# A change to a kernel

A Trainium2 kernel in raw Bass. Each change is traced through the code before it is run; then its result is given, and at the end why.

## The inputs

From the reference program:

~~~python
kernel_name = 'mk_gnn_resnorm_d4_gnn_r32_3bca52'
~~~

The reference program's inputs, by name, type and shape:

~~~text
x: float32 [3125, 128]
src: int32 [100000]
dst: int32 [100000]
edge_attr_16: float32 [100000, 16]
edge_attr_32: float32 [100000, 32]
edge_type_9: int32 [100000]
L0_gnn_Wl1: float32 [128, 128]
L0_gnn_bl1: float32 [128]
L0_gnn_Wr1: float32 [128, 128]
L0_gnn_Wl2: float32 [128, 128]
L0_gnn_bl2: float32 [128]
L0_gnn_Wr2: float32 [128, 128]
L1_gnn_W_msg: float32 [128, 128]
L1_gnn_b_msg: float32 [128]
L1_gnn_edge_embed: float32 [9, 128]
L1_gnn_W_ih: float32 [384, 128]
L1_gnn_W_hh: float32 [384, 128]
L1_gnn_b_ih: float32 [384]
L1_gnn_b_hh: float32 [384]
L2_gnn_vn_emb: float32 [1, 128]
L2_gnn_conv_edge_w: float32 [3, 16, 128]
L2_gnn_conv_edge_b: float32 [3, 128]
L2_gnn_conv_w1: float32 [3, 128, 256]
L2_gnn_conv_b1: float32 [3, 256]
L2_gnn_conv_w2: float32 [3, 256, 128]
L2_gnn_conv_b2: float32 [3, 128]
L2_gnn_bn_gamma: float32 [3, 128]
L2_gnn_bn_beta: float32 [3, 128]
L2_gnn_vn_w1: float32 [2, 128, 256]
L2_gnn_vn_b1: float32 [2, 256]
L2_gnn_vn_g1: float32 [2, 256]
L2_gnn_vn_be1: float32 [2, 256]
L2_gnn_vn_w2: float32 [2, 256, 128]
L2_gnn_vn_b2: float32 [2, 128]
L2_gnn_vn_g2: float32 [2, 128]
L2_gnn_vn_be2: float32 [2, 128]
L3_gnn_Wl0: float32 [128, 128]
L3_gnn_bl0: float32 [128]
L3_gnn_Wr0: float32 [128, 128]
L3_gnn_br0: float32 [128]
L3_gnn_We0: float32 [32, 128]
L3_gnn_att0: float32 [4, 32]
L3_gnn_b0: float32 [128]
L3_gnn_g0: float32 [128]
L3_gnn_be0: float32 [128]
L3_gnn_Wl1: float32 [128, 128]
L3_gnn_bl1: float32 [128]
L3_gnn_Wr1: float32 [128, 128]
L3_gnn_br1: float32 [128]
L3_gnn_We1: float32 [32, 128]
L3_gnn_att1: float32 [4, 32]
L3_gnn_b1: float32 [128]
L3_gnn_g1: float32 [128]
L3_gnn_be1: float32 [128]
L3_gnn_Wl2: float32 [128, 128]
L3_gnn_bl2: float32 [128]
L3_gnn_Wr2: float32 [128, 128]
L3_gnn_br2: float32 [128]
L3_gnn_We2: float32 [32, 128]
L3_gnn_att2: float32 [1, 128]
L3_gnn_b2: float32 [128]
L3_gnn_g2: float32 [128]
L3_gnn_be2: float32 [128]
~~~

## The kernel

This version passes the check below. Parts that the changes do not touch are left out, as marked.

~~~python
import concourse.bass as bass
from concourse import mybir
from contextlib import ExitStack
F32, I32 = mybir.dt.float32, mybir.dt.int32
ALU, ACT, AX = mybir.AluOpType, mybir.ActivationFunctionType, mybir.AxisListType
P = 128
D = 128
N, E = 3125, 100000
TILES = -(-N // P)
NP = TILES * P
CH = 4
GE = CH * P
GROUPS = -(-E // GE)
CHUNKS = GROUPS * CH
EP = GROUPS * GE
STEPS = GROUPS + TILES - 1
RING = 8
PEEL = 12
NSG = STEPS + 4
NSP = STEPS + 12
BF16, F16 = mybir.dt.bfloat16, mybir.dt.float16
TYPES = 9
CROWS = GROUPS // 2
BIG = 1e30
EPS = 1e-5
INV = (1.0 + EPS) ** -0.5
# ... lines 27 to 32 stand in the diff
BANKS = len(BLOCKS)
assert (STEPS - PEEL) % (2 * RING) == 0 and NSG % (2 * RING) == 0 and CHUNKS % CROWS == 0
VEC_COLS = ["L2_gnn_vn_emb", "L2_gnn_conv_b1", "L2_gnn_conv_b2", "L2_gnn_bn_gamma", "L2_gnn_bn_beta", "L2_gnn_vn_b1",
            "L2_gnn_vn_g1", "L2_gnn_vn_be1", "L2_gnn_vn_b2", "L2_gnn_vn_g2", "L2_gnn_vn_be2", "L1_gnn_b_ih", "L1_gnn_b_hh",
            "L3_gnn_g0", "L3_gnn_be0", "L3_gnn_g1", "L3_gnn_be1"]
VEC_ROWS = (["L0_gnn_bl1", "L0_gnn_bl2", "L3_gnn_g2", "L3_gnn_be2"]
            + [f"L3_gnn_{v}{l}" for l in range(3) for v in ("bl", "br", "att", "b")])
def stages():
    whole = lambda *names: [(*n, False) for n in names]
    pieces = lambda *names: [(*n, True) for n in names]
    def norm(name):
# ... lines 44 to 50 left out
    for l in (1, 2):
        yield from whole(("dve", f"sage {l} edges"))
# ... lines 53 to 57 left out
    yield from whole(("dve", "gru edges"))
# ... lines 59 to 64 left out
    for l in range(3):
        yield from pieces(("pe", f"gin {l} rows"), ("act", f"gin {l} rows out"))
        yield from whole(("dve", f"gin {l} edges"))
# ... lines 68 to 76 left out
    for l in range(3):
        yield from pieces(("pe", f"gat {l} transpose"), ("act", f"gat {l} transposed"), ("pe", f"gat {l} left"),
                          ("dve", f"gat {l} left out"), ("pe", f"gat {l} right"), ("dve", f"gat {l} right out"),
                          ("act", f"gat {l} right part 0"), ("dve", f"gat {l} right rest 1"),
                          ("act", f"gat {l} right part 1"), ("dve", f"gat {l} right rest 2"),
                          ("act", f"gat {l} right part 2"))
        yield from whole(("dve", f"gat {l} edges"))
        yield from norm(f"gat {l}")
    yield from pieces(("dve", "gat 2 affine"), ("act", "gat 2 relu"))
# ... lines 86 to 90 left out
def build(nc, a, out):
    ctx = ExitStack()
    with ctx:
# ... lines 94 to 113 left out
        ident = sb("ident", [P, P])
# ... lines 115 to 120 left out
        ends, endi, past_g = hr[:, 2000:2000 + GROUPS], hr[0:TILES - 1, 2200:2200 + GROUPS].bitcast(I32), \
            hr[:, 2400:2400 + GROUPS]
# ... lines 123 to 129 left out
        step_i = sb("step_i", [1, 3 * NSP], I32)
        tile_i, need_i, slot_i = (step_i[:, k * NSP:(k + 1) * NSP] for k in range(3))
        group_i = sb("group_i", [1, NSP], I32)
        idx_in = xr[:, 0:3 * CHUNKS].bitcast(I32).rearrange("p (k c) -> p k c", k=3)
        packed = w1[:, 0:GROUPS * 16]
# ... lines 135 to 139 left out
        taken_g = sb("taken_g", [1, GROUPS])
        taken_i = sb("taken_i", [1, GROUPS], I32)
# ... lines 142 to 146 left out
        Gall = arena[:, 0:RING * CH * D]
        G = [Gall[:, i * CH * D:(i + 1) * CH * D] for i in range(RING)]
# ... lines 149 to 164 left out
        OHTB = [spare[i // 2][:, i % 2 * 256:(i % 2 + 1) * 256].bitcast(BF16) for i in range(RING)]
        OHB = [spare[RING // 2 + i // 2][:, i % 2 * 256:(i % 2 + 1) * 256].bitcast(BF16) for i in range(RING)]
        msg, lk = spare[RING:RING + 2], spare[RING + 2:RING + 4]
# ... lines 168 to 170 left out
        score = [sb(f"score{i}", [P, 16]) for i in range(4)]
# ... lines 172 to 198 left out
        ps = ctx.enter_context(nc.psum_tensor("ps", [P, 4096], F32))
        def bank(i, n=512, p=P):
            return ps[0:p, 512 * i:512 * i + n]
# ... lines 202 to 205 left out
        pen_rows = nc.dram_tensor("penalty_rows", (GROUPS * 16, P), F32, kind="Internal").ap()
# ... lines 207 to 234 left out
        before = dict(rows=0, listed=0, gathered=[0] * RING)
        def sems(name, *kinds, rows=0):
            d = {k: sem(f"{name}_{k}") for k in ("onehot", "scattered", "added", *kinds)}
            d["gathered"], d["gathered before"] = gathered, list(before["gathered"])
            used = [-(-(GROUPS - q) // RING) for q in range(RING)]
            d["landed"], d["passes before"] = groups_landed, len(EDGES)
            before["gathered"] = [b + 16 * CH * k for b, k in zip(before["gathered"], used)]
            d["listed"], d["listed before"] = lists_made, before["listed"]
            before["listed"] += GROUPS // 2 + 1
            if rows:
                d["edge_data"], d["rows"], d["rows before"] = edge_rows_in, rows, before["rows"]
                before["rows"] += 16 * rows * NSG // RING
            EDGES.append(name)
            return d
# ... lines 249 to 255 stand in the diff
               for l in range(3)]
        ALL = [*GIN, *GAT]
        HEADS = [4, 4, 1]
        def begin(eng, name):
            if TURNS[name]:
                eng.wait_ge(turn, TURNS[name])
            if PIECES[name]:
                for p in range(len(COLS)):
                    eng.wait_ge(piece[p], PIECES[name])
        def by_piece(eng, name):
            assert (name, True) in [s[1:] for s in ORDER]
            eng.wait_ge(turn, TURNS[name])
            for p, (c, w) in enumerate(COLS):
                if PIECES[name]:
                    eng.wait_ge(piece[p], PIECES[name])
                yield p, slice(c, c + w), range(c // P, (c + w) // P)
        STORES = 16 * 4
        PASS_TABLES = (*[f"gin {l} edges" for l in range(3)],
                       *[f"gat {l} edges" for l in range(3)])
        IN_TABLE = {name: STORES + 16 * len(COLS) * (k + 1) for k, name in enumerate(PASS_TABLES)}
        block = ctx.enter_context(nc.Block())
        def held(eng, semaphore, value):
            if not (isinstance(value, int) and value < 1):
                eng.wait_ge(semaphore, value)
        def on(s):
            return not isinstance(s, int) or s >= 0
        def walk(eng, body, ahead=0, rounds=1, each_turn=None):
            for s in range(-ahead, PEEL):
                body(s, s % RING)
            span = rounds * RING
            with eng.Fori(0, (STEPS - PEEL) // span) as j:
                if each_turn:
                    each_turn()
                for k in range(PEEL, PEEL + span):
                    body(j * span + k, k % RING)
        def rows_landed(s, u, S):
            n = S["rows"]
            return (s - u) * (16 * n // RING) + (16 * n + S["rows before"])
        def columns_of(b):
            return slice(BLOCKS[b][0] * P, (BLOCKS[b][-1] + 1) * P)
        @block.sync
        def _(sp):
            sp.dma_start(src_g[:, 0:CHUNKS], a["src_cols"]).then_inc(lists_in, 16)
            sp.dma_start(endi[:, :], a["dst_ends"].to_broadcast([TILES - 1, GROUPS])).then_inc(lists_in, 16)
# ... lines 300 to 312 left out
            def store_turned(s, u):
                row = s * P if isinstance(s, int) else sp.snap(s * P)
                held(sp, onehots_copied, s + 1)
                sp.dma_start(onehots16[bass.ds(row, P), :], turned16[u % 2]).then_inc(onehots_stored[u % 2], 16)
            def edge_rows(S, l_at, depth, parts, then=None):
                sp.wait_ge(stored, IN_TABLE[l_at])
                def load(s, u):
                    g = sp.value_load(group_i[0:1, bass.ds(s, 1)], min_val=0, max_val=GROUPS - 1)
                    held(sp, S["projected"], s - depth + 1)
                    if "scanned" in S:
                        held(sp, S["scanned"], s - depth + 1)
# ... lines 324 to 342 left out
            begin(sp, "sage 1 edges")
# ... lines 344 to 356 left out
            for k, name in enumerate(SUMS):
                begin(sp, name)
                for t in range(TILES):
                    i = k * TILES + t
                    held(sp, summed_up, TILES + i - len(ADJ) + 1 if i >= len(ADJ) else 0)
                    sp.dma_start(ADJ[i % len(ADJ)], adjacency_t[t * P:(t + 1) * P, :]).then_inc(counts_in[i % len(ADJ)], 16)
            for l in range(3):
                store(f"gin {l} rows out", hr, table)
                def gin_parts(g, u, s, l=l):
                    sp.dma_start(ea1[u % 4][0:64, :], a["ea16"][bass.ds(g * 64, 64), :]).then_inc(GIN[l]["edge_data"][u], 16)
# ... lines 367 to 369 left out
                edge_rows(GIN[l], f"gin {l} edges", 4, gin_parts, turned_parts if l == 0 else None)
# ... lines 371 to 375 left out
            for l in range(3):
                store(f"gat {l} left out", hr, table)
                H = HEADS[l]
                begin(sp, f"gat {l} edges")
# ... lines 380 to 382 left out
                def gat_parts(g, u, s, l=l, H=H):
                    sp.dma_start(ea4[u][:, :], a["ea32"][bass.ds(g * P, P), :]).then_inc(GAT[l]["edge_data"][u], 16)
                    sp.dma_start(pn[u][0:CH * H, :],
                                 pen_rows[bass.ds(g * 16, CH * H), :]).then_inc(GAT[l]["edge_data"][u], 16)
                    sp.dma_start(OHTB[u], onehots16[bass.ds(s * P, P), :]).then_inc(GAT[l]["edge_data"][u], 16)
                edge_rows(GAT[l], f"gat {l} edges", 4, gat_parts)
# ... lines 389 to 396 left out
            sp.wait_ge(stored, IN_TABLE["gat 2 edges"] + 16 * len(COLS))
        @block.gpsimd
        def _(pool):
# ... lines 400 to 427 left out
            def order_fields(s):
                g = pool.value_load(group_i[0:1, bass.ds(s, 1)], min_val=0, max_val=GROUPS - 1)
                pool.tensor_copy(fields[:, bass.ds(s * 16, 16)], packed[:, bass.ds(g * 16, 16)]).then_inc(fcopy, 1)
# ... lines 431 to 436 left out
            for S, name in zip(ALL, EDGES):
                pool.wait_ge(stored, IN_TABLE[name])
                def list_rows(k, slot, S=S):
                    pool.tensor_copy(idx8[slot][:, :], src_g[:, bass.ds(k * 2 * CH, 2 * CH)]).then_inc(S["listed"], 1)
# ... lines 441 to 447 left out
                def announce(k, slot, part, S=S):
# ... lines 449 to 451 left out
                    pool.sem_inc(S["landed"], 1)
                def fetch_groups(k, slot, S=S, list_rows=list_rows, fetch_rows=fetch_rows, announce=announce):
                    given_back = S["weighted"] if "weighted" in S else S["projected"]
# ... lines 455 to 458 left out
                    if reused:
                        if slot % 4 == 0:
                            pool.reg_load(taken, taken_i[0:1, bass.ds(k * 2 - RING, RING)])
                        for part in range(2):
                            pool.reg_alu(done[part], taken[slot % 4 * 2 + part], 1, ALU.max)
                        pool.wait_ge(given_back, pool.snap(done[0], min_val=1, max_val=STEPS))
                        pool.sem_inc(pairs_begun, 1)
                    pool.wait_ge(S["listed"], k + (1 + S["listed before"]))
# ... lines 467 to 471 left out
                    if reused:
                        pool.wait_ge(given_back, pool.snap(done[1], min_val=1, max_val=STEPS))
                        pool.sem_inc(pairs_begun, 1)
                    fetch_rows(slot, range(CH, 2 * CH))
                pairs, fetch = GROUPS // 2, fetch_groups
# ... lines 477 to 483 left out
                pool.wait_ge(S["listed"], pairs + 1 + S["listed before"])
# ... lines 485 to 487 left out
        def _(act):
# ... lines 489 to 505 left out
            def order_fields(s):
                g = act.value_load(group_i[0:1, bass.ds(s, 1)], min_val=0, max_val=GROUPS - 1)
                act.copy(fields[:, bass.ds(s * 16, 16)], packed[:, bass.ds(g * 16, 16)]).then_inc(fcopy, 1)
# ... lines 509 to 514 left out
            for t in range(TILES):
                steps = STEPS
                if t < TILES - 1:
                    steps = act.value_load(steps_to_end[t:t + 1, 0:1], min_val=1, max_val=STEPS)
                held(act, counts_out[t % 2], FLUSH * (t // 2))
                for b in range(PARTS):
                    cs = columns_of(b) if b < BANKS else slice(NP, COUNTED)
                    counted = ps[:, cs] if b < BANKS else bank(BANKS, TYPES + 1)
# ... lines 523 to 529 left out
            begin(act, "sage 1 edges")
# ... lines 531 to 552 left out
            out_of_psum("gru transposed", ht, ACT.Identity, bias=vn[:, 0:1])
            for l in range(3):
                out_of_psum(f"gin {l} rows out", hr)
                S = GIN[l]
                begin(act, f"gin {l} edges")
                def rectify(s, u, S=S):
                    act.wait_ge(S["projected"], s + 1)
                    held(act, S["scattered"], s - RING + 1)
                    act.activation(rows[u], bank(2 + u % 2), ACT.Relu).then_inc(S["rectified"], 1)
                def copy_turned(s, u):
                    act.wait_ge(onehots_turned, s + 1)
                    held(act, onehots_stored[u % 2], (s - u % 2) * 8)
                    act.copy(turned16[u % 2], bank(4 + u % 2)).then_inc(onehots_copied, 1)
                def body(s, u, rectify=rectify, copies=l == 0):
                    rectify(s + 1, (u + 1) % RING)
                    if copies and on(s - 1):
                        copy_turned(s - 1, u - 1)
                rectify(0, 0)
                walk(act, body, rounds=13)
# ... lines 572 to 575 left out
                if l < 2:
                    stage(f"gin {l} virtual up out")
                    for k in range(2):
                        v = act.activation(vm[:, k:k + 1], ps[:, 512 * k:512 * k + 1], ACT.Relu,
                                           scale=vs1[:, 2 * l + k:2 * l + k + 1], bias=vb1[:, 2 * l + k:2 * l + k + 1])
                    v.then_inc(turn, 1)
                    stage(f"gin {l} virtual down out")
                    act.activation(vt[:, :], ps[:, 0:1], ACT.Relu, scale=vs2[:, l:l + 1],
# ... lines 584 to 587 left out
                out_of_psum(f"gin {l} down out", w1, ACT.Relu if l < 2 else ACT.Identity,
                            scale=bnv[:, 2 * l:2 * l + 1], bias=bnv[:, 2 * l + 1:2 * l + 2])
            root_of("gin norm root")
            tile_of = [act.alloc_register(f"tile_of_step{u}") for u in range(RING)]
            for l in range(3):
                H = HEADS[l]
                C = D // H
                S = GAT[l]
                if l == 0:
                    out_of_psum("gat 0 transposed", ht)
                else:
                    out_of_psum(f"gat {l} transposed", ht, ACT.Relu, scale=W[f"col_L3_gnn_g{l - 1}"][:, 0:1],
                                bias=W[f"col_L3_gnn_be{l - 1}"][:, 0:1])
                for k in range(3):
                    for p, cs, ts in pieces(f"gat {l} right part {k}"):
                        act.copy(right_parts[:, k, ts.start:ts.stop],
# ... lines 604 to 609 stand in the diff
                    at = act.snap(tile_of[u], min_val=0, max_val=TILES - 1) * (H * (C + 1))
                    held(act, S["added"], s)
                    act.wait_ge(S["scale"], s + 1)
                    for h in range(H):
# ... lines 614 to 620 stand in the diff
                        act.wait_ge(S["max_drop"], s + 1)
                        act.activation(scl[u % 2][:, 0:H], mdif[u % 2][:, 0:H], ACT.Exp).then_inc(S["scale"], 1)
                        act.wait_ge(S["delta"], s + 1)
                        act.activation(fall[:, 0:KH], delta[:, 0:KH], ACT.Relu, scale=-1.0).then_inc(S["fall"], 1)
                        act.wait_ge(S["fall"], s + 1)
                        wt = WT[u % 2][:, 0:KH * (C + 1)].rearrange("p (k c) -> p k c", c=C + 1)
                        act.activation(bank(0, KH), fall[:, 0:KH], ACT.Exp, scale=-1.0)
                        act.activation(wt[:, :, C], fall[:, 0:KH], ACT.Exp, scale=-1.0).then_inc(S["weight"], 1)
                    held(act, S["onehot"], s + AHEAD)
                    for c in range(CH):
                        act.activation(far[:, c * P:(c + 1) * P], iota_d[:, :], ACT.Abs, scale=-1.0,
                                       bias=dloc[:, bass.ds((s + AHEAD) * CH + c, 1)]).then_inc(S["far"], 1)
                    act.wait_ge(S["far"], (s + AHEAD + 1) * CH)
                    held(act, S["scattered"], s)
                    act.activation(OHB[(u + AHEAD) % RING], far, ACT.Relu, scale=-1.0, bias=1.0)
                    act.activation(OH[(u + AHEAD) % RING][:, :], far, ACT.Relu, scale=-1.0,
                                   bias=1.0).then_inc(S["onehot"], 1)
                walk(act, body, AHEAD, rounds=13)
                rescale(STEPS - 1, (STEPS - 1) % RING)
                root_of(f"gat {l} norm root")
            for p, cs, _ in pieces("gat 2 relu"):
# ... lines 642 to 644 left out
        def _(pe):
# ... lines 646 to 651 left out
            def transpose_all(name, x):
                for p, _, ts in pieces(name):
                    for t in ts:
                        m = pe.transpose(ps[:, t * P:(t + 1) * P], x[:, t * P:(t + 1) * P], ident[:, :])
# ... lines 656 to 666 left out
            def scatter(s, u, S):
                if not (isinstance(s, int) and s < 2):
                    pe.wait_ge(S["added"], s - 1)
                for c in range(CH):
                    m = pe.matmul(bank(u % 2, P), rows[u][:, c * D:(c + 1) * D], OH[u][:, c * P:(c + 1) * P],
# ... lines 672 to 674 left out
            pe.matmul(bank(1, GROUPS, 1), ones[0:TILES - 1, 0:1], past_g[0:TILES - 1, :], start=True, stop=True)
            pe.matmul(bank(0, NSP), ones[0:TILES - 1, :], past[0:TILES - 1, :], start=True, stop=True).then_inc(turn, 1)
            begin(pe, "adjacency")
            def count_edges(s, u):
                t = pe.value_load(tile_i[0:1, bass.ds(s, 1)], min_val=0, max_val=TILES - 1)
                pe.wait_ge(edge_onehots, s + 1)
                for b in range(PARTS):
                    pe.wait_ge(bank_copied, t * PARTS + (b + 1))
                    for c in range(CH):
                        to = ps[:, columns_of(b)] if b < BANKS else bank(BANKS, TYPES + 1)
# ... lines 685 to 694 left out
            for t in range(TILES):
                m = pe.transpose(ps[0:TYPES + 1, t * P:(t + 1) * P],
                                 types_of_tile[:, t * (TYPES + 1):(t + 1) * (TYPES + 1)], ident[:, :])
            m.then_inc(turn, 1)
            begin(pe, "sage 1 edges")
            def turn_tile(t):
                if t == 0:
                    pe.wait_ge(counts_in[0], 16)
                for b in range(BANKS):
# ... lines 704 to 707 left out
                    for j in BLOCKS[b]:
                        m = pe.transpose(ps[:, j * P:(j + 1) * P], counted[:, j * P:(j + 1) * P], ident[:, :])
# ... lines 710 to 716 left out
            for t in range(TILES):
# ... lines 718 to 720 left out
                held(pe, sums_out, t)
                sum_tile(bank(BANKS, P), res, by_source[t % 2])
            def sum_rows(name, x):
                begin(pe, name)
                for t in range(TILES):
# ... lines 726 to 728 left out
                    sum_tile(bank(i % 4, P), x, ADJ[i % len(ADJ)])
            for l in (1, 2):
                if l == 2:
                    sum_rows("sage 2 edges", hr)
# ... lines 733 to 735 left out
            sum_rows("gru edges", res)
# ... lines 737 to 744 left out
            need_of, slot_of = ([pe.alloc_register(f"{what}_of_step{u}") for u in range(RING)] for what in ("need", "slot"))
            need = pe.alloc_register("need_of_this_step")
            for l in range(3):
                transpose_all(f"gin {l} rows", ht)
                S = GIN[l]
                begin(pe, f"gin {l} edges")
                def load_steps(s, u):
                    if u % CH == 0:
                        pe.reg_load([of[u + k] for of in (need_of, slot_of) for k in range(CH)],
                                    step_i[0:1, NSP:3 * NSP].rearrange("p (k s) -> p k s", k=2)[:, :, bass.ds(s, CH)])
                def project(s, u, S=S, l=l):
# ... lines 756 to 758 left out
                    pe.matmul(bank(2 + u % 2), ea1[u % 4][:, :], W["L2_conv_edge"][:, l * CH * D:(l + 1) * CH * D],
                              start=True, stop=False)
                def add_rows(s, u, S=S):
                    at = pe.snap(slot_of[u], min_val=0, max_val=(RING - 1) * CH * D)
                    pe.reg_alu(need, need_of[u], 1, ALU.max)
                    pe.wait_ge(S["landed"], pe.snap(need, min_val=1, max_val=GROUPS) + S["passes before"] * GROUPS)
                    pe.matmul(bank(2 + u % 2), ident[:, :], Gall[:, bass.ds(at, CH * D)], start=False,
                              stop=True).then_inc(S["projected"], 1)
                load_steps(0, 0)
                project(0, 0)
                add_rows(0, 0)
                def body(s, u, S=S, load_steps=load_steps, project=project, add_rows=add_rows, turns=l == 0):
                    load_steps(s + 1, (u + 1) % RING)
                    project(s + 1, (u + 1) % RING)
                    pe.wait_ge(S["onehot"], s + 1)
                    pe.wait_ge(S["rectified"], s + 1)
                    scatter(s, u, S).then_inc(S["scattered"], 1)
                    add_rows(s + 1, (u + 1) % RING)
                    if turns:
                        held(pe, onehots_copied, s - 1)
                        for c in range(CH):
                            m = pe.transpose(bank(4 + u % 2)[:, c * P:(c + 1) * P], OH[u][:, c * P:(c + 1) * P], ident[:, :])
                        m.then_inc(onehots_turned, 1)
                walk(pe, body, rounds=13)
# ... lines 783 to 799 left out
            tile_of = [pe.alloc_register(f"tile_of_step{u}") for u in range(RING)]
            for l in range(3):
                H = HEADS[l]
                C = D // H
                KH = CH * H
                S = GAT[l]
                transpose_all(f"gat {l} transpose", res if l == 0 else w1)
                rows_of(f"gat {l} left", ht, W[f"L3_gnn_Wl{l}"][:, :])
                rows_of(f"gat {l} right", ht, W[f"L3_gnn_Wr{l}"][:, :])
                begin(pe, f"gat {l} edges")
                term = [bank(1), bank(2)]
                score_t, scan_back, sums = bank(3, P, KH), bank(4, KH + CH), bank(7, H * (C + 1))
                SR, Y = CH * (H + 1), 2 * H + 1
                found = bank(5, 3 * CH * Y).rearrange("p (c k y) -> p c k y", c=CH, k=3)
                in_parts = parts[:, 0:3 * (SR + H)].bitcast(BF16).rearrange("p (k x half) -> p k x half", k=3,
# ... lines 815 to 831 stand in the diff
                    for c in range(CH):
                        m = pe.matmul(sums, OH[u][:, c * P:(c + 1) * P],
                                      WT[u % 2][:, c * H * (C + 1):(c + 1) * H * (C + 1)],
                                      start=(c == 0), stop=(c == CH - 1))
                    m.then_inc(S["scattered"], 1)
                def look_up(s, u, S=S, H=H, SR=SR, Y=Y, found=found, in_parts=in_parts):
                    pe.wait_ge(S["onehot"], s + 1)
                    pe.wait_ge(S["parts"], s * 4 + 3)
                    held(pe, S["joined"], s)
                    for c in range(CH):
                        m = pe.matmul(found[:, c, :, 0:H + 1], OHB[u][:, c * P:(c + 1) * P],
                                      in_parts[:, :, c * (H + 1):(c + 1) * (H + 1)], start=True, stop=True)
                    if on(s - 1):
                        for c in range(CH):
                            m = pe.matmul(found[:, c, :, H + 1:Y], OHTB[(u - 1) % RING][:, c * P:(c + 1) * P],
                                          in_parts[:, :, SR:SR + H], start=True, stop=True)
                    m.then_inc(S["looked_up"], 1)
                def body(s, u, S=S, KH=KH, project=project, sum_weighted=sum_weighted, look_up=look_up):
                    if on(s + 1):
                        look_up(s + 1, (u + 1) % RING)
                    if on(s - 1):
                        sum_weighted(s - 1, (u - 1) % RING)
                    if on(s + 2):
                        pe.wait_ge(S["scanned"], s + 3)
                        pe.matmul(scan_back, scanned[0:KH + CH, :], ident[0:KH + CH, 0:KH + CH], start=True,
                                  stop=True).then_inc(S["scan_back"], 1)
                    if on(s + 4):
                        project(s + 4, (u + 4) % RING)
                    if on(s + 3):
                        pe.wait_ge(S["score"], s + 4)
                        pe.transpose(score_t, score[(u + 3) % 4][:, 0:KH], ident[:, :]).then_inc(S["score_t"], 1)
                walk(pe, body, AHEAD, rounds=13)
                sum_weighted(STEPS - 1, (STEPS - 1) % RING)
        @block.vector
        def _(dve):
# ... lines 867 to 889 left out
            def norm_out(name, dst, x):
                for p, _, ts in pieces(name):
                    link(dve.reciprocal(rstd[:, ts.start:ts.stop], root[:, ts.start:ts.stop]))
                    for t in ts:
                        ins = dve.tensor_scalar(dst[:, t * D:(t + 1) * D], x[:, t * D:(t + 1) * D], st[:, t, 0:1],
                                                rstd[:, t:t + 1], ALU.subtract, ALU.mult)
                    ins.then_inc(piece[p], 1)
            targets = bank(7, P)
            def one_hot(s, u, S):
                dve.tensor_tensor(OH[u][:, :].rearrange("p (c d) -> p c d", d=P),
                                  dloc[:, bass.ds(s * CH, CH)][:, :, None].to_broadcast([P, CH, P]),
                                  targets[:, None, :].to_broadcast([P, CH, P]), ALU.is_equal).then_inc(S["onehot"], 1)
            def finish(S):
                dve.wait_ge(S["landed"], GROUPS * (1 + S["passes before"]))
# ... lines 904 to 914 left out
            link(dve.tensor_scalar(past_g[0:TILES - 1, :], iota_s[0:TILES - 1, 0:GROUPS], gl[0:TILES - 1, 0:1], None,
# ... lines 916 to 921 left out
            link(dve.tensor_copy(tstep[:, :], bank(0, NSP)))
            link(dve.tensor_tensor(gstep[:, :], iota_s[:, :], tstep[:, :], ALU.subtract))
            link(dve.tensor_scalar(gstep[:, :], gstep[:, :], float(GROUPS - 1), None, ALU.min))
            link(dve.tensor_copy(tile_i[0:1, :], tstep[0:1, :]))
# ... lines 926 to 930 left out
            link(dve.tensor_tensor(taken_g[:, :], bank(1, GROUPS, 1), iota_s[0:1, 0:GROUPS], ALU.add))
# ... lines 932 to 943 left out
            def order_fields(s):
                g = dve.value_load(group_i[0:1, bass.ds(s, 1)], min_val=0, max_val=GROUPS - 1)
                dve.tensor_copy(fields[:, bass.ds(s * 16, 16)], packed[:, bass.ds(g * 16, 16)]).then_inc(fcopy, 1)
# ... lines 947 to 954 left out
            link(dve.tensor_scalar(stays[:, 0:NSP - 1], stays[:, 0:NSP - 1], 0.5, 4 * BIG, ALU.subtract, ALU.mult))
            link(dve.tensor_scalar(tstep[:, :], tstep[:, :], float(P), None, ALU.mult))
# ... lines 957 to 962 left out
            link(dve.tensor_scalar(pv[:, :, 1:P], pv[:, :, 1:P], 1.0, BIG, ALU.subtract, ALU.mult))
# ... lines 964 to 966 left out
            for l in range(3):
                link(dve.tensor_scalar(bnv[:, 2 * l:2 * l + 1], V["bn_gamma"][:, l:l + 1], INV, None, ALU.mult))
                link(dve.tensor_tensor(bnv[:, 2 * l + 1:2 * l + 2], V["conv_b2"][:, l:l + 1], bnv[:, 2 * l:2 * l + 1],
                                       ALU.mult))
                link(dve.tensor_tensor(bnv[:, 2 * l + 1:2 * l + 2], bnv[:, 2 * l + 1:2 * l + 2],
                                       V["bn_beta"][:, l:l + 1], ALU.add))
            for scale, bias, g, b, be in ((vs1, vb1, "vn_g1", "vn_b1", "vn_be1"), (vs2, vb2, "vn_g2", "vn_b2", "vn_be2")):
                link(dve.tensor_scalar(scale[:, :], V[g][:, :], INV, None, ALU.mult))
                link(dve.tensor_tensor(bias[:, :], V[b][:, :], scale[:, :], ALU.mult))
# ... lines 976 to 980 left out
            def edge_onehots_of(s, u):
                held(dve, bank_counted, s * PARTS)
                dve.tensor_tensor(TARGETS[u % 2].rearrange("p (c d) -> p c d", d=P),
                                  dloc[:, bass.ds(s * CH, CH)][:, :, None].to_broadcast([P, CH, P]),
                                  iota_d[:, None, :].to_broadcast([P, CH, P]), ALU.is_equal)
                dve.tensor_tensor(TOHB[u % 2][:, :, 0:TYPES],
                                  fields[:, bass.ds(s * 16 + 12, CH)][:, :, None].to_broadcast([P, CH, TYPES]),
                                  iota_t[:, None, :].to_broadcast([P, CH, TYPES]), ALU.is_equal)
                for c in range(CH):
                    m = dve.tensor_scalar(SOH[u % 2][c], node_ids, fields[:, bass.ds(s * 16 + c, 1)], None, ALU.is_equal)
# ... lines 991 to 1004 left out
            def sums_of(name):
# ... lines 1006 to 1009 left out
                for t in range(TILES):
# ... lines 1011 to 1015 left out
                    summed = bank((first + t - TILES) % 4, P) if first else bank(BANKS, P)
                    dve.tensor_copy(agg[:, t * P:(t + 1) * P], summed).then_inc(sums_out, 1)
# ... lines 1018 to 1030 left out
            for l in (1, 2):
                sums_of(f"sage {l} edges")
                for p, _, ts in pieces(f"sage {l} mean"):
                    for t in ts:
                        cs = slice(t * D, (t + 1) * D)
                        ins = dve.scalar_tensor_tensor(out=w1[:, cs], in0=ps[:, cs], scalar=rdeg[:, t:t + 1],
                                                       in1=W[f"L0_gnn_bl{l}"][:, :], op0=ALU.mult, op1=ALU.add)
# ... lines 1038 to 1044 left out
            sums_of("gru edges")
            for p, cs, _ in pieces("gru hn gated"):
                dve.scalar_tensor_tensor(out=w1[:, cs], in0=ps[:, cs], scalar=V_gru[1][:, 2:3], in1=w1[:, cs],
                                         op0=ALU.add, op1=ALU.mult).then_inc(piece[p], 1)
            for p, cs, _ in pieces("gru in add"):
                dve.tensor_tensor(w1[:, cs], w1[:, cs], ps[:, cs], ALU.add).then_inc(piece[p], 1)
            for p, cs, _ in pieces("gru state"):
                link(dve.tensor_tensor(hr[:, cs], ht[:, cs], w1[:, cs], ALU.subtract))
                link(dve.tensor_tensor(hr[:, cs], hr[:, cs], w2[:, cs], ALU.mult))
                dve.tensor_tensor(hr[:, cs], hr[:, cs], w1[:, cs], ALU.add).then_inc(piece[p], 1)
            for p, cs, ts in pieces("gru norm stats"):
                link(dve.tensor_tensor(w1[:, cs], ps[:, cs], res[:, cs], ALU.add))
                row_stats(p, ts, w1)
            norm_out("gru norm out", res, w1)
            tile_of, need_of, slot_of = ([dve.alloc_register(f"{what}_of_step{u}") for u in range(RING)]
                                         for what in ("tile", "need", "slot"))
            need = dve.alloc_register("need_of_this_step")
            by_step = step_i[0:1, :].rearrange("p (k s) -> p k s", k=3)
            def load_steps(s, u):
                if u % CH == 0:
                    dve.reg_load([of[u + k] for of in (tile_of, need_of, slot_of) for k in range(CH)],
# ... lines 1066 to 1077 stand in the diff
            def add_sums(s, u, S):
                if not (isinstance(s, int) and s < 1):
                    dve.wait_ge(S["added"], s)
                dve.wait_ge(S["scattered"], s + 1)
                w = agg[:, bass.ds(tile_at(u) * P, P)]
                dve.tensor_tensor(w, w, bank(u % 2, P), ALU.add).then_inc(S["added"], 1)
            for l in range(3):
                S = GIN[l]
                stage(f"gin {l} edges")
                link(dve.memset(agg[:, 0:NP], 0.0))
                link(dve.tensor_copy(targets, iota_d[:, :]))
# ... lines 1089 to 1091 left out
                load_steps(0, 0)
                one_hot(0, 0, S)
                def body(s, u, S=S):
                    load_steps(s + 1, (u + 1) % RING)
                    one_hot(s + 1, (u + 1) % RING, S)
                    add_sums(s, u, S)
                walk(dve, body, rounds=13)
# ... lines 1099 to 1118 left out
            for l in range(3):
                H = HEADS[l]
                C = D // H
                KH = CH * H
                HC = H * (C + 1)
                S = GAT[l]
                for p, cs, ts in pieces(f"gat {l} left out"):
                    dve.tensor_tensor(tiled(hr[:, cs]), tiled(ps[:, cs]), per_row(f"L3_gnn_bl{l}", len(ts)),
                                      ALU.add).then_inc(piece[p], 1)
                for p, cs, ts in pieces(f"gat {l} right out"):
                    dve.tensor_tensor(tiled(w1[:, cs]), tiled(ps[:, cs]), per_row(f"L3_gnn_br{l}", len(ts)),
                                      ALU.add).then_inc(piece[p], 1)
                for k in (1, 2):
                    for p, cs, ts in pieces(f"gat {l} right rest {k}"):
                        dve.tensor_tensor(tiled(w1[:, cs]), tiled(w1[:, cs]),
                                          right_parts[:, k - 1, ts.start:ts.stop], ALU.subtract).then_inc(piece[p], 1)
                stage(f"gat {l} edges")
                link(dve.memset(agg[:, 0:TILES * HC], 0.0))
                link(dve.memset(sval[:, KH:KH + H], -BIG))
                link(dve.memset(scanned[:, :], 2 * BIG))
                term = [bank(1), bank(2)]
                score_t, scan_back, sums = bank(3, P, KH), bank(4, KH + CH), bank(7, HC)
# ... lines 1141 to 1143 left out
                found = bank(5, 3 * CH * Y).rearrange("p (c k y) -> p c y k", c=CH, k=3)
# ... lines 1145 to 1151 left out
                def join(s, u):
                    dve.wait_ge(S["looked_up"], s + 1)
                    known = slice(0, Y if on(s - 1) else H + 1)
                    dve.tensor_reduce(of_chunk[:, :, known], found[:, :, known, :], AX.X,
                                      ALU.add).then_inc(S["joined"], 1)
                def chunk_max(s, u):
                    so = of_chunk
                    dve.wait_ge(S["joined"], s + 1)
                    dve.scalar_tensor_tensor(out=by_chunk(sval[:, 0:KH]), in0=so[:, :, H:H + 1].to_broadcast([P, CH, H]),
                                             scalar=-BIG, in1=so[:, :, 0:H], op0=ALU.add,
                                             op1=ALU.min).then_inc(S["chunk_max"], 1)
                def new_max(s, u):
                    held(dve, S["kept"], s)
                    dve.wait_ge(S["chunk_max"], s + 1)
                    dve.tensor_reduce(mnew, sval[:, 0:KH + H].rearrange("p (c h) -> p h c", c=CH + 1), AX.X,
# ... lines 1167 to 1171 left out
                def rest_of_parts(s, u):
                    dve.wait_ge(S["parts"], s * 4 + 2)
                    dve.tensor_tensor(parts[:, 2 * X:3 * X], parts[:, X:2 * X], high_half(parts[:, X:2 * X]),
                                      ALU.subtract).then_inc(S["parts"], 1)
                def max_drop(s, u):
                    dve.wait_ge(S["parts"], s * 4 + 5)
                    dve.tensor_tensor(mdif[u % 2][:, 0:H], sval[:, KH:KH + H], mnew,
                                      ALU.subtract).then_inc(S["max_drop"], 1)
                def keep_max(s, u):
                    dve.wait_ge(S["max_drop"], s + 1)
                    dve.tensor_scalar(sval[:, KH:KH + H], mnew, stays[:, bass.ds(s, 1)], -BIG, ALU.min,
                                      ALU.max).then_inc(S["kept"], 1)
# ... lines 1184 to 1190 stand in the diff
                    dve.tensor_tensor_scan(out=scanned[0:KH, :], data0=pn[u][0:KH, :], data1=score_t, initial=-BIG,
# ... lines 1192 to 1199 stand in the diff
                                      term[u % 2].rearrange("p (c f) -> p c f", f=D), att[:, None, :].to_broadcast([P, CH, D]), ALU.mult).then_inc(S["attended"], 1)
                def sum_scores(s, u):
                    dve.wait_ge(S["attended"], s + 1)
                    dve.tensor_reduce(by_chunk(score[u % 4][:, 0:KH], True),
                                      lk[u % 2].rearrange("p (c h k) -> p c h k", c=CH, h=H), AX.X,
                                      ALU.add).then_inc(S["score"], 1)
                def below_max(s, u):
                    dve.wait_ge(S["joined"], s + 2)
                    dve.tensor_tensor(by_chunk(delta[:, 0:KH]), by_chunk(score[u % 4][:, 0:KH], True),
                                      of_chunk[:, :, H + 1:Y], ALU.subtract).then_inc(S["delta"], 1)
                def seg_rhs(s, u):
                    lst = last[:, bass.ds(s * CH, CH)]
                    dve.wait_ge(S["scan_back"], s + 1)
                    dve.tensor_tensor(by_chunk(parts[:, 0:SR]), by_chunk(scan_back, True),
                                      lst[:, :, None].to_broadcast([P, CH, H + 1]), ALU.mult).then_inc(S["parts"], 1)
                def take_sums(s, u):
                    w = agg[:, bass.ds(tile_at(u) * HC, HC)]
                    dve.wait_ge(S["rescaled"], s + 1)
                    dve.wait_ge(S["scattered"], s + 1)
                    dve.tensor_tensor(w, w, sums, ALU.add).then_inc(S["added"], 1)
                def weigh(s, u):
                    dve.wait_ge(S["weight"], s + 1)
                    wt = WT[u % 2][:, 0:KH * (C + 1)].rearrange("p (k c) -> p k c", c=C + 1)
                    dve.tensor_tensor(wt[:, :, 0:C],
                                      rows_of_step(u).rearrange("p (k c) -> p k c", c=C),
                                      bank(0, KH)[:, :, None].to_broadcast([P, KH, C]), ALU.mult).then_inc(S["weighted"], 1)
                closing = [(attend, 3), (seg_rhs, 2), (chunk_max, 1), (sum_scores, 3), (new_max, 1), (take_sums, -1),
                           (split_parts, 2), (weigh, 0), (rest_of_parts, 2)]
# ... lines 1228 to 1237 stand in the diff
                walk(dve, body, AHEAD, rounds=13)
                for work, k in closing:
                    work(STEPS - 1 + k, (STEPS - 1 + k) % RING)
                take_sums(STEPS - 1, (STEPS - 1) % RING)
                for k, more in (("projected", 4), ("onehot", AHEAD),
                                ("score_t", 3), ("scan_back", 2)):
                    dve.wait_ge(S[k], STEPS + more)
                finish(S)
                av = agg[:, 0:TILES * HC].rearrange("p (t h c) -> p t h c", h=H, c=C + 1)
                for p, cs, ts in pieces(f"gat {l} norm stats"):
                    at = slice(ts.start, ts.stop)
                    rd = rden[:, at, 0:H]
                    link(dve.tensor_scalar(rd, av[:, at, :, C], 1e-30, None, ALU.max))
                    link(dve.reciprocal(rd, rd))
                    for h in range(H):
                        ins = dve.tensor_tensor(tiled(w1[:, cs])[:, :, h * C:(h + 1) * C], av[:, at, h, 0:C],
                                                rden[:, at, h:h + 1].to_broadcast([P, len(ts), C]), ALU.mult)
# ... lines 1255 to 1257 left out
                norm_out(f"gat {l} norm out", w1, w1)
            for p, cs, ts in pieces("gat 2 affine"):
                link(dve.tensor_tensor(tiled(w1[:, cs]), tiled(w1[:, cs]), per_row("L3_gnn_g2", len(ts)), ALU.mult))
# ... lines 1261 to 1266 left out
def kernel(**inputs):
# ... lines 1268 to 1283 left out
    host["dst_ends"] = dst[GE - 1:EP:GE].reshape(1, GROUPS)
# ... lines 1285 to 1320 left out
~~~

## The check

Each version is built for the chip and then run in the instruction-level simulator with its race detector on. The run must end, and the outputs must be finite and agree with the reference within bounds. A version can fail by a data race, a semaphore race, a deadlock, NaN or inf, wrong values, a read of memory that it has not written, or a refusal by the build. The simulator fills memory that was never written with NaN and refuses most reads of bytes that still belong to an earlier tile. The race detector takes semaphore waits and drains, with what follows from them, as order. Queue order serves between TensorE's matmuls and transposes, except in the row-tile case below; on another engine it does not order a compute instruction's write after an earlier compute instruction's read, whatever the distance. It also counts as data races, when nothing orders them, two engines on one PSUM bank and 32-partition quadrant, reads included; two matmuls from different row tiles of one tiling mode into one bank and quadrant; and two Pool instructions in which different Q7 cores both read or both write the same 16 partitions, the cores being counted from each operand's start partition. A wait on an engine's compute instruction covers its earlier compute instructions. Most reads of SBUF or PSUM bytes last written under another tensor's name are refused, padding included.

## Change 1, to the kernel above

~~~diff
--- before.py
+++ after.py
@@ -27,6 +27,7 @@
 COLS = [(a, min(512, NP - a)) for a in range(0, NP, 512)]
 DVE_SHARE, ACT_SHARE = 72, 96
 AHEAD = 7
+EARLY, LATE = slice(0, 256), slice(256, 512)
 HALF = NP // 2
 COUNTED = NP + TYPES + 1
 BLOCKS = [range(4 * b, min(4 * b + 4, TILES)) for b in range(-(-TILES // 4))]
@@ -249,7 +250,7 @@
         EDGES = []
         SUMS = ("sage 2 edges", "gru edges")
         GIN = [sems(f"gin {l} edges", "projected", "rectified", rows=1) for l in range(3)]
-        GAT = [sems(f"gat {l} edges", "projected", "summed", "leaky", "attended", "score",
+        GAT = [sems(f"gat {l} edges", "projected", "fifth", "summed", "leaky", "attended", "score",
                     "score_t", "scanned", "scan_back", "parts", "looked_up", "joined", "chunk_max",
                     "max_drop", "kept",
                     "far", "scale", "delta", "fall", "weight", "weighted", "rescaled", rows=3)
@@ -604,6 +605,7 @@
                                  w1[:, cs].rearrange("p (t f) -> p t f", f=D)).then_inc(piece[p], 1)
                 begin(act, f"gat {l} edges")
                 act.wait_ge(stored, IN_TABLE[f"gat {l} edges"])
+                term = [bank(1), bank(2)]
                 def rescale(s, u, S=S, H=H, C=C):
                     if u == 0:
                         act.reg_load(tile_of, tile_i[0:1, bass.ds(s, RING)])
@@ -614,7 +616,14 @@
                         w = agg[:, bass.ds(at + h * (C + 1), C + 1)]
                         m = act.activation(w, w, ACT.Identity, scale=scl[u % 2][:, h:h + 1])
                     m.then_inc(S["rescaled"], 1)
-                def body(s, u, S=S, H=H, C=C, KH=CH * H, rescale=rescale):
+                def fifth_of(s, u, S=S):
+                    act.wait_ge(S["projected"], s + 1)
+                    held(act, S["leaky"], s - 1)
+                    act.activation(msg[u % 2][:, LATE], term[u % 2][:, LATE], ACT.Identity,
+                                   scale=0.2).then_inc(S["fifth"], 1)
+                def body(s, u, S=S, H=H, C=C, KH=CH * H, rescale=rescale, fifth_of=fifth_of):
+                    if on(s + 3):
+                        fifth_of(s + 3, (u + 3) % RING)
                     if on(s - 1):
                         rescale(s - 1, (u - 1) % RING)
                     if on(s):
@@ -815,17 +824,22 @@
                                                                             half=2)[:, :, :, 1]
                 def project(s, u, S=S, l=l):
                     if u == 0:
-                        pe.reg_load(tile_of, tile_i[0:1, bass.ds(s, RING)])
+                        pe.reg_load([*tile_of, *need_of, *slot_of],
+                                    step_i[0:1, :].rearrange("p (k s) -> p k s", k=3)[:, :, bass.ds(s, RING)])
                     t = pe.snap(tile_of[u], min_val=0, max_val=TILES - 1)
+                    at = pe.snap(slot_of[u], min_val=0, max_val=(RING - 1) * CH * D) + LATE.start
                     right = [xrb[:, bass.ds(t * (3 * D) + k * D, D)] for k in range(3)]
                     pe.wait_ge(S["edge_data"][u], rows_landed(s, u, S))
                     held(pe, S["attended"], s - 1)
                     pe.matmul(term[u % 2], ea4[u], W[f"L3_gnn_We{l}"][:, :], start=True, stop=False)
                     for c in range(CH):
                         for k in range(3):
-                            m = pe.matmul(term[u % 2][:, c * D:(c + 1) * D], OHTB[u][:, c * P:(c + 1) * P],
-                                          right[k], start=False, stop=(c == CH - 1 and k == 2))
-                    m.then_inc(S["projected"], 1)
+                            pe.matmul(term[u % 2][:, c * D:(c + 1) * D], OHTB[u][:, c * P:(c + 1) * P],
+                                      right[k], start=False, stop=False)
+                    pe.reg_alu(need, need_of[u], 1, ALU.max)
+                    pe.wait_ge(S["landed"], pe.snap(need, min_val=1, max_val=GROUPS) + S["passes before"] * GROUPS)
+                    pe.matmul(term[u % 2][:, LATE], ident[:, :], Gall[:, bass.ds(at, LATE.stop - LATE.start)],
+                              start=False, stop=True).then_inc(S["projected"], 1)
                 def sum_weighted(s, u, S=S, H=H, C=C):
                     pe.wait_ge(S["weighted"], s + 1)
                     held(pe, S["added"], s)
@@ -1066,12 +1080,9 @@
                                  by_step[:, :, bass.ds(s, CH)])
             def tile_at(u):
                 return dve.snap(tile_of[u], min_val=0, max_val=TILES - 1)
-            def rows_of_step(u):
+            def rows_of_step(u, cs=slice(0, CH * D)):
                 at = dve.snap(slot_of[u], min_val=0, max_val=(RING - 1) * CH * D)
-                return Gall[:, bass.ds(at, CH * D)]
-            def rows_of_step(u):
-                at = dve.snap(slot_of[u], min_val=0, max_val=(RING - 1) * CH * D)
-                return Gall[:, bass.ds(at, CH * D)]
+                return Gall[:, bass.ds(at + cs.start, cs.stop - cs.start)]
             def needed_by(u):
                 dve.reg_alu(need, need_of[u], 1, ALU.max)
                 return dve.snap(need, min_val=1, max_val=GROUPS)
@@ -1184,7 +1195,7 @@
                 def add_terms(s, u):
                     dve.wait_ge(S["landed"], needed_by(u) + S["passes before"] * GROUPS)
                     dve.wait_ge(S["projected"], s + 1)
-                    dve.tensor_tensor(msg[u % 2], rows_of_step(u), term[u % 2],
+                    dve.tensor_tensor(msg[u % 2][:, EARLY], rows_of_step(u, EARLY), term[u % 2][:, EARLY],
                                       ALU.add).then_inc(S["summed"], 1)
                 def scan(s, u):
                     dve.wait_ge(S["score_t"], s + 1)
@@ -1192,8 +1203,11 @@
                                            op0=ALU.add, op1=ALU.max).then_inc(S["scanned"], 1)
                 def leak(s, u):
                     dve.wait_ge(S["summed"], s + 1)
-                    dve.scalar_tensor_tensor(out=term[u % 2], in0=msg[u % 2], scalar=0.2, in1=msg[u % 2], op0=ALU.mult,
-                                             op1=ALU.max).then_inc(S["leaky"], 1)
+                    dve.scalar_tensor_tensor(out=term[u % 2][:, EARLY], in0=msg[u % 2][:, EARLY], scalar=0.2,
+                                             in1=msg[u % 2][:, EARLY], op0=ALU.mult, op1=ALU.max)
+                    dve.wait_ge(S["fifth"], s + 1)
+                    dve.tensor_tensor(term[u % 2][:, LATE], term[u % 2][:, LATE], msg[u % 2][:, LATE],
+                                      ALU.max).then_inc(S["leaky"], 1)
                 def attend(s, u):
                     dve.wait_ge(S["leaky"], s + 1)
                     dve.tensor_tensor(lk[u % 2].rearrange("p (c f) -> p c f", f=D),
@@ -1228,10 +1242,10 @@
                 begins = [(add_terms, 3), (max_drop, 0), (scan, 2), (keep_max, 0), (join, 1), (leak, 3), (below_max, 0)]
                 def body(s, u):
                     for work, k in closing:
+                        if work == weigh and on(s + 3):
+                            load_steps(s + 3, (u + 3) % RING)
                         if on(s - 1 + k):
                             work(s - 1 + k, (u - 1 + k) % RING)
-                        if work == weigh and on(s + 3):
-                            load_steps(s + 3, (u + 3) % RING)
                     for work, k in begins:
                         if on(s + k):
                             work(s + k, (u + k) % RING)
~~~

### Trace

**Step 1, the hunks in order.**
- Constants: `EARLY` is columns 0 to 255 and `LATE` is 256 to 511.
- GAT semaphores: a new one, `fifth`.
- ACT: a `term` list naming PSUM banks 1 and 2.
- ACT: a new `fifth_of`, which reads `term[u % 2][:, LATE]` and writes `msg[u % 2][:, LATE]`. It is called first in `body` for step s+3.
- PE `project`: one `reg_load` now fills 24 registers (tile, need, slot). It adds a wait on `landed` and an identity matmul of `Gall` into the LATE half of `term`. `projected` moves to that matmul.
- DVE `rows_of_step`: a duplicate definition goes and a column argument comes.
- DVE `add_terms`: narrowed to EARLY.
- DVE `leak`: split into an EARLY instruction and, after a wait on `fifth`, a LATE one.
- DVE `body`: `load_steps(s + 3)` moves from after `weigh` to before it.

**Step 2, the numbers.** GROUPS = ceil(100000/512) = 196 and TILES = 25, so STEPS = 220 and NSP = 232. `walk` on the GAT pass starts at s = -7, peels up to s = 11, then runs 208 steps in two turns of 104. The last s is 219, with u = 3.

**Step 3, the PE register load.** Does `step_i` viewed as `(k s)` give tile, need and slot in that order? It does: `tile_i, need_i, slot_i = (step_i[:, k * NSP:(k + 1) * NSP] ...)`, matching `[*tile_of, *need_of, *slot_of]`. The first load is at project step 0. The last with u == 0 is step 216, reading 216 to 223, below 232. The Trainium skill does not say how many registers one load may fill. The largest printed load elsewhere is the DVE's 12, so that point stays open, with nothing printed against 24.

**Step 4, the new matmul.** The largest `at` is 7·512 + 256 = 3840, and 3840 + 256 = 4096, the end of `Gall`. The output is 256 fp32 columns inside one bank. The group opens with `start=True` over all 512 columns, and everything later adds with `start=False`, so the LATE half holds edge term, right rows and gathered rows, while EARLY lacks only the gathered rows, which `add_terms` adds. The fp32 identity form matches `add_rows` in the GIN pass. The arithmetic splits correctly.

**Step 5, can the new `landed` wait hang PE?** In PE's `body(s)`, `project(s + 4)` now needs the group of step s+4. Each step takes at most one new group, and the ring holds eight, so the slot needed belongs to a group last used no later than step s-4. `sum_weighted(s - 1)` earlier in the same body has already waited for `weighted` of s. DVE can also reach `weigh(s)` without this project: `seg_rhs(s + 2)` needs `scan_back`, issued earlier in PE's body(s), and `take_sums(s - 1)` needs `scattered`, also earlier. So weighted steps can reach s against a need of s+4, the same distance of four as `add_terms(s + 3)` against `weigh(s - 1)` before. The `announce` lines are left out, so the exact lag of `landed` is not visible. No cycle appears in the printed lines.

**Step 6, are gathered rows overwritten while PE reads them?** Pool waits on `weighted`. `weigh(s)` follows `add_terms(s)` on DVE, and `add_terms` waits on `projected` of s+1, which the identity matmul increments. The reuse is therefore behind PE's read.

**Step 7, the moved `load_steps`.** It acts when (u+3) % 4 == 0, that is u = 1 or 5. At u = 1 it overwrites registers 4 to 7. `weigh(s - 1)` uses register 0, and `take_sums(s - 2)`, which uses register 7, stands earlier in `closing`. At u = 5 registers 0 to 3 change, while `weigh` reads 4. At the tail, `weigh(219, 3)` reads register 3, and the last load (s = 217) touched 4 to 7. The move is harmless.

**Step 8, `msg` reuse.** `fifth_of(s)` writes the buffer that `leak(s - 2)` read. `held(act, S["leaky"], s - 1)` waits for s-1 leaks, which are leaks 0 to s-2. DVE's read of `msg` LATE follows `dve.wait_ge(S["fifth"], s + 1)`. Both directions are covered.

**Step 9, `term` banks between ACT and DVE.** What orders `fifth_of(s)` with `add_terms(s)`? ACT waits for `act.wait_ge(S["projected"], s + 1)` and for older leaks. DVE waits for `landed` and the same `projected` count. Then ACT reads columns 256 to 511 of bank 1 or 2 and DVE reads columns 0 to 255 of the same bank, on all 128 partitions.

First trip, s = 0, u = 0, bank 1. Both engines are in their body(-3). The matmul raises `projected` to 1, and both reads are released at once. `leaky` must reach -1, so `held` emits nothing. ACT's `fifth_of(0)` waits for no `summed`. DVE's `add_terms(0)` waits for no `fifth`.

**Step 10, a longer chain?** In a middle trip, DVE body(s) runs the closing work before `add_terms(s + 3)`. The ACT results it needs there are `weight` of s-1 and `rescaled` of s-2, both issued in ACT's body(s-1). `fifth_of(s + 3)` is the first work of ACT's body(s), after all of those. So no DVE wait before `add_terms(s + 3)` covers it. The other way, ACT's wait before it is for `leaky` of s+2, which covers leak(s+1) and nothing of step s+3. At step 219 the waits have the same form.

**Step 11, the leak's write.** The EARLY `scalar_tensor_tensor` writes `term[u % 2][:, EARLY]` after `summed` alone; `dve.wait_ge(S["fifth"], s + 1)` stands after it. So a DVE write to the bank is also unordered with ACT's read. The Trainium skill's PSUM page states that two engines on one bank and quadrant collide even at disjoint columns, with reads against reads included. Splitting by columns thus gives no protection, since EARLY and LATE share one 2 KiB bank.

**Step 12, remaining places.** PE's next write to the bank waits for `attended` of s-1, behind the LATE leak and so behind `fifth`. The LATE `tensor_tensor` takes one PSUM input and one SBUF input, which is legal, and writes fp32.

**Step 13, weighing.** Values, slots and progress look sound. The unordered ACT read against the DVE read, and then the DVE write, of banks 1 and 2 exists from step 0 of the first GAT layer and does not depend on the schedule. The forecast is a data race reported as a PSUM bank conflict; the 24-register load is a lesser doubt.

Verdict before the run: it fails with a data race (chance of passing: 4 in 100).

### Result

The version failed with a data race.

~~~text
PsumBankConflict: PSUM bank conflict (core 0): Activation READ(ps) and the earlier DVE WRITE(ps) both use PSUM bank 1, partitions 0-31, and nothing orders them: the earlier instruction is DVE instruction #3467 and engine Activation is only synchronized with DVE instructions through #3461.
Prior Instruction I-89832 : DVE TensorScalarPtr wait:S[gat 0 edges_summed]>=1 out=[dt.float32@ps_set+512:[[4096, 128], [1, 256]]] in=[dt.float32@w2_set+1024:[[3200, 128], [1, 256]], 0.2, dt.float32@w2_set+1024:[[3200, 128], [1, 256]]] op0=AluOpType.mult reverse0=False op1=AluOpType.max reverse1=False apply_transpose=False is_tensor_scalar_addr=False is_scalar_tensor_tensor=True is_tensor_tensor_scan=False negate_second_output=False 
Current Instruction I-12999 : ACT Activation wait:S[gat 0 edges_projected]>=1 out=[dt.float32@w2_set+1280:[[3200, 128], [1, 256]]] in=[dt.float32@ps_set+768:[[4096, 128], [1, 256]], 0, 0.2, 0] func=ActivationFunctionType.Identity  update:S[gat 0 edges_fifth]++1
~~~

## Trying a fix

Step 11 found it: the DVE write of `ps_set+512` after `summed` is `leak(0)`'s EARLY half, and ACT's read of `ps_set+768` after `projected` is `fifth_of(0)`, both in bank 1. ACT must finish before DVE's first access, the read in `add_terms` that step 9 names.

~~~diff
--- before.py
+++ after.py
@@ -1196,4 +1196,5 @@
                     dve.wait_ge(S["landed"], needed_by(u) + S["passes before"] * GROUPS)
                     dve.wait_ge(S["projected"], s + 1)
+                    dve.wait_ge(S["fifth"], s + 1)
                     dve.tensor_tensor(msg[u % 2][:, EARLY], rows_of_step(u, EARLY), term[u % 2][:, EARLY],
                                       ALU.add).then_inc(S["summed"], 1)
~~~

The wait puts `add_terms` and both halves of `leak` behind ACT's read. The next `fifth_of` on that bank follows `projected`, hence `attended`, hence the older DVE accesses. No cycle appears: `fifth_of(s + 3)` opens ACT's body(s) and needs only `project(s + 3)` and `leak(s + 1)`, both from earlier bodies. A lag of `landed` in left-out lines, or a fault hidden later in the pass, remains the risk. Chance of passing: 85 in 100.

The patched version passed the check.

The run confirms that the added wait clears the conflict and lets the check end; the patched version was not run on a chip. It cures the fault. DVE's EARLY addition no longer overlaps ACT's scaling of the same step, and the waits on `projected` in `add_terms` and on `fifth` in `leak` are now redundant. "ACT must finish before" states one choice: an increment on `leak`'s EARLY write, awaited by `fifth_of`, would separate the accesses too, since the LATE half already waits for `fifth`.

## Why change 1 failed

The deciding rule is the one on the PSUM page of the Trainium skill: accesses by two engines are kept apart by bank and quadrant, not by column. Before the change the printed edge loop had only PE and DVE on `term`, ordered by `projected` and `attended`. A chip would be harmed if the accesses overlap: the page reports PSUM_COLLISION and wrong data, disjoint columns included.

The trace in hindsight. The trace's forecast was right. Steps 9 to 11 decided it: step 9 found the shared `projected` release, step 10 found no longer chain, and step 11 named the EARLY write that the message reports. The patched version keeps the 24-register `reg_load`, so the doubt of step 3 is settled for build and simulator. It also keeps the new `landed` wait on PE and the moved `load_steps`, and the passing run is consistent with steps 5 and 7; step 5 rested partly on the left-out `announce` lines, as it said.

To carry over. When a second engine is given some of the columns of a PSUM tile, check that every access by one engine to that 2 KiB bank and quadrant, reads included, is ordered with the other engine's; disjoint columns do not separate them.
